# Layer-normed windowed attention followed by a four-bit-rounded SiLU-gated feed-forward block

A Trainium2 kernel in raw Bass for eight cores, and a series of changes to it. Each change is traced through the code, then its result is given.

`attention` walks chunks of 512 tokens and eight head pairs per chunk: TensorE projects Q, K and V, `scores` fills PSUM from `PS_S`, VectorE takes row maxima, ScalarE exponentiates, DMA transposes turn the probabilities, and `weighted` multiplies them by V. Between these steps the generator `rounding` rounds the feed-forward weights to a block-scaled four-bit grid and stores them in DRAM. After `c.fence()`, `ffn` loads these weights transposed, rounds the activations in pairs of slices inside `step`, and adds the residual. Two wide SBUF tensors, `bfar` and `far`, hold all ring slots at fixed column offsets. Each engine has one counting semaphore and each DMA slot its own; a `Line` emits a wait only for a count that its engine has not passed yet.

## The inputs

The reference program's inputs, by name, type and shape, before any split over the cores:

~~~text
L0_attn_x: float32 [32, 2048, 1024]
L0_attn_wq: float32 [1024, 1024]
L0_attn_wkv: float32 [1024, 2048]
L0_attn_wo: float32 [1024, 1024]
L0_attn_bo: float32 [1024]
L0_ffn_w_gate: float32 [2816, 1024]
L0_ffn_w_up: float32 [2816, 1024]
L0_ffn_w_down: float32 [1024, 2816]
~~~

## The kernel

This version passes the check below.

~~~python
import numpy as np
import ml_dtypes
from contextlib import ExitStack
import concourse.bass as bass
import concourse.mybir as mybir
from concourse.bass_utils import run_bass_kernel_spmd
F32 = mybir.dt.float32
BF16 = mybir.dt.bfloat16
AF = mybir.ActivationFunctionType
ALU = mybir.AluOpType
AX = mybir.AxisListType
NCORES = 8
SEQ = 2048
DM = 1024
H = 16
W = 128
FI = 2816
CHUNK = 512
PAIRS = H // 2
CPS = SEQ // CHUNK
A_WQ = 0
A_WK = 8192
A_WV = 16384
A_WO = 24576
A_XNT = 32768
A_QZ = A_XNT + 2 * 4096
A_KR = A_QZ + 2 * 1024
A_VR = A_KR + 8 * 1024
VSLOTS = 9
A_VZ = A_VR + VSLOTS * 1040
A_P = A_VZ + 1040
A_PT = A_P + 4 * 1024
A_AO = A_PT + 4 * 1024
A_AOT = A_AO + 4 * 256
A_XN = A_AOT + 2 * 4096
A_JNK = A_XN + 2 * 1024
A_R = A_JNK + 1024
A_WOUT = A_R + 2 * 512
A_ZK = A_WOUT + 2 * 512
A_END = A_ZK + 128
WGQ = 0
WUQ = 22528
WDQ = 45056
F_XQT = 67584
F_XQ = F_XQT + 3 * 1024
F_HQ = F_XQ + 1024
F_HQT = F_HQ + 2 * FI
F_R = F_HQT + 2 * FI
F_END = F_R + 2 * 512
NBF = max(A_END, F_END)
Q_V = 0
Q_W = 1024
Q_S = 2048
Q_AM = 3072
Q_SC = Q_AM + 128
Q_RC = Q_SC + 256
LN = Q_RC + 128
NM = LN + 64
RS = NM + 16
EXPO = RS + 8
OV = EXPO + 8
B_XL = OV
B_XR = B_XL + 2 * 1024
B_WX = B_XR + 2 * 1024
B_BO = B_WX + 2 * 512
G_SG = OV
G_H = G_SG + 1024
G_HX = G_H + 1024
G_X1 = G_HX + 1024
G_XR = G_X1 + 2 * 1024
NF32 = max(B_BO + 1024, G_XR + 2 * 1024)
PS_D = 0
PS_AV = 1024
PS_S = 2048
LO_C = 1.15 * 4194304.0
SQ_K = float(np.sqrt(0.18 * 4194304.0))
SHRINK = -(1.0 - 2.0 ** -21)
SLICES = [(j * 512, min(512, FI - j * 512)) for j in range((FI + 511) // 512)]
NS = len(SLICES)
DOWN_K = [0, 0, 6, 6, 5, 5]
ENGS = ("sync", "scalar", "vector", "tensor", "gpsimd")
class Sem:
    def __init__(self, nc, es, name):
        self.h = es.enter_context(nc.semaphore(name))
        self.name = name
        self.n = 0
    def take(self, k=1):
        self.n += k
        return self.n
class Prog:
    def __init__(self, nc):
        self.nc = nc
        self.streams = {e: [] for e in ENGS}
    def on(self, eng, fn):
        self.streams[eng].append(fn)
    def emit(self):
        with self.nc.Block() as b:
            for eng, part in (("sync", b.sync), ("scalar", b.scalar), ("vector", b.vector),
                              ("tensor", b.tensor), ("gpsimd", b.gpsimd)):
                fns = self.streams[eng]
                part(lambda e, fns=fns: [f(e) for f in fns])
class Line:
    def __init__(self, prog, eng, sem, inline):
        self.prog, self.eng, self.sem, self.inline = prog, eng, sem, inline
        self.passed = {}
    def step(self, fn, after=()):
        n = self.sem.take(1)
        need = self.fresh(after)
        sem, inline = self.sem, self.inline
        def run(e):
            held = need[-1:] if inline else []
            for s, k in need[:len(need) - len(held)]:
                e.wait_ge(s.h, k)
            ins = fn(e)
            for s, k in held:
                ins.wait_op(s.h, k, "sem-ge")
            ins.then_inc(sem.h, 1)
        self.prog.on(self.eng, run)
        return (sem, n)
    def dma(self, fn, slot, after=()):
        n = slot.take(16)
        need = self.fresh(after)
        def run(e):
            for s, k in need:
                e.wait_ge(s.h, k)
            fn(e).then_inc(slot.h, 16)
        self.prog.on(self.eng, run)
        return (slot, n)
    def hold(self, after):
        need = self.fresh(after)
        self.prog.on(self.eng, lambda e: [e.wait_ge(s.h, k) for s, k in need])
    def fresh(self, after):
        need = []
        for tok in after:
            if tok is not None and self.passed.get(tok[0].name, 0) < tok[1]:
                self.passed[tok[0].name] = tok[1]
                need.append(tok)
        return need
class Core:
    def __init__(self, nc, es):
        self.nc, self.es = nc, es
        self.prog = Prog(nc)
        self.pe = Line(self.prog, "tensor", Sem(nc, es, "s_pe"), False)
        self.act = Line(self.prog, "scalar", Sem(nc, es, "s_act"), True)
        self.dve = Line(self.prog, "vector", Sem(nc, es, "s_dve"), True)
        self.pool = Line(self.prog, "gpsimd", Sem(nc, es, "s_pool"), False)
        self.sp = Line(self.prog, "sync", Sem(nc, es, "s_sp"), False)
        self.lines = (self.pe, self.act, self.dve, self.pool, self.sp)
        self.slots = []
        self.bfar = es.enter_context(nc.sbuf_tensor("bfar", [128, NBF], BF16))
        self.far = es.enter_context(nc.sbuf_tensor("far", [128, NF32], F32))
        self.ps = es.enter_context(nc.psum_tensor("ps", [128, 4096], F32))
        self.mask = es.enter_context(nc.sbuf_tensor("mask_sb", [W, W], BF16))
        self.ident = es.enter_context(nc.sbuf_tensor("ident_sb", [W, W], BF16))
    def ring(self, name, n):
        made = [Sem(self.nc, self.es, f"{name}{i}") for i in range(n)]
        self.slots += made
        return made
    def b(self, off, dims, part=0, np_=128):
        return bass.AP(self.bfar, part * NBF + off, [[NBF, np_]] + dims)
    def f(self, off, dims):
        return bass.AP(self.far, off, [[NF32, 128]] + dims)
    def p(self, col, dims, part=0, np_=128):
        return bass.AP(self.ps, part * 4096 + col, [[4096, np_]] + dims)
    def fence(self):
        tokens = [(ln.sem, ln.sem.n) for ln in self.lines if ln.sem.n]
        tokens += [(s, s.n) for s in self.slots if s.n]
        for ln in self.lines:
            ln.hold(tokens)
class Quant:
    def __init__(self, core, r_off):
        self.c, self.r_off = core, r_off
        self.sq, self.v, self.r = {}, {}, {}
        self.tmp = {}
    def amax(self, g, src, nw, after):
        c, nb = self.c, nw // 16
        self.tmp[g] = c.dve.step(lambda e: e.tensor_reduce(
            out=c.f(Q_AM + (g % 3) * 32, [[1, nb], [1, 1]]), in_=src,
            axis=AX.X, op=ALU.max, apply_absolute_value=True), after)
    def scale(self, g, nw):
        c, nb = self.c, nw // 16
        self.tmp[g] = c.dve.step(lambda e: e.tensor_scalar(
            out=c.f(Q_SC + (g % 3) * 32, [[1, nb]]), in0=c.f(Q_AM + (g % 3) * 32, [[1, nb]]),
            scalar1=1.0 / 6.0, scalar2=1e-12, op0=ALU.mult, op1=ALU.max), [self.tmp[g]])
    def recip(self, g, nw):
        c, nb = self.c, nw // 16
        self.tmp[g] = c.dve.step(lambda e: e.reciprocal(
            out=c.f(Q_RC + (g % 3) * 32, [[1, nb]]),
            in_=c.f(Q_SC + (g % 3) * 32, [[1, nb]])), [self.tmp[g]])
    def ratio(self, g, src, nw):
        c, nb = self.c, nw // 16
        self.v[g] = c.dve.step(lambda e: e.scalar_tensor_tensor(
            out=c.f(Q_V + (g % 2) * 512, [[16, nb], [1, 16]]), in0=src, scalar=SHRINK,
            in1=c.f(Q_RC + (g % 3) * 32, [[1, nb], [0, 16]]),
            op0=ALU.mult, op1=ALU.mult), [self.sq.get(g - 2), self.tmp[g]])
    def square(self, g, nw):
        c = self.c
        self.sq[g] = c.act.step(lambda e: e.activation(
            out=c.f(Q_W + (g % 2) * 512, [[1, nw]]), in_=c.f(Q_V + (g % 2) * 512, [[1, nw]]),
            func=AF.Square, scale=SQ_K), [self.r.get(g - 2), self.v[g]])
    def shift(self, g, nw):
        c = self.c
        self.tmp[g] = c.dve.step(lambda e: e.scalar_tensor_tensor(
            out=c.f(Q_S, [[1, nw]]), in0=c.f(Q_W + (g % 2) * 512, [[1, nw]]), scalar=LO_C,
            in1=c.f(Q_V + (g % 2) * 512, [[1, nw]]), op0=ALU.add, op1=ALU.add),
            [self.r.get(g - 1), self.sq[g]])
    def round(self, g, nw):
        c = self.c
        self.r[g] = c.dve.step(lambda e: e.scalar_tensor_tensor(
            out=c.b(self.r_off + (g % 2) * 512, [[1, nw]]),
            in0=c.f(Q_W + (g % 2) * 512, [[1, nw]]), scalar=LO_C, in1=c.f(Q_S, [[1, nw]]),
            op0=ALU.add, op1=ALU.subtract), [self.tmp[g]])
    def put(self, g, dst, nw, after):
        c, nb = self.c, nw // 16
        return c.dve.step(lambda e: e.tensor_tensor(
            out=dst, in0=c.b(self.r_off + (g % 2) * 512, [[16, nb], [1, 16]]),
            in1=c.f(Q_SC + (g % 3) * 32, [[1, nb], [0, 16]]), op=ALU.mult),
            list(after) + [self.r[g]])
def ln_scalars(c, base, col, n, stats):
    def col8(i):
        return c.f(base + i * 8 + col, [[1, n]])
    sm, ssq, rstd, bias, nm, t1, ve = (col8(i) for i in range(7))
    half = c.f(EXPO, [[1, n]])
    tok = c.pool.step(lambda e: e.tensor_scalar(
        out=nm, in0=sm, scalar1=-1.0 / DM, scalar2=None, op0=ALU.mult), stats)
    tok = c.pool.step(lambda e: e.tensor_tensor(out=t1, in0=nm, in1=nm, op=ALU.mult), [tok])
    tok2 = c.pool.step(lambda e: e.tensor_scalar(
        out=ve, in0=ssq, scalar1=1.0 / DM, scalar2=None, op0=ALU.mult), [])
    tok = c.pool.step(lambda e: e.tensor_tensor(out=ve, in0=ve, in1=t1, op=ALU.subtract),
                      [tok, tok2])
    tok = c.pool.step(lambda e: e.tensor_scalar(
        out=ve, in0=ve, scalar1=0.0, scalar2=1e-5, op0=ALU.max, op1=ALU.add), [tok])
    tok = c.pool.step(lambda e: e.tensor_tensor(out=rstd, in0=ve, in1=half, op=ALU.pow), [tok])
    tok = c.pool.step(lambda e: e.tensor_tensor(out=t1, in0=rstd, in1=rstd, op=ALU.mult), [tok])
    tok = c.pool.step(lambda e: e.tensor_tensor(out=t1, in0=t1, in1=ve, op=ALU.mult), [tok])
    tok = c.pool.step(lambda e: e.tensor_scalar(
        out=t1, in0=t1, scalar1=-0.5, scalar2=1.5, op0=ALU.mult, op1=ALU.add), [tok])
    tok = c.pool.step(lambda e: e.tensor_tensor(out=rstd, in0=rstd, in1=t1, op=ALU.mult), [tok])
    return c.pool.step(lambda e: e.tensor_tensor(out=bias, in0=nm, in1=rstd, op=ALU.mult),
                       [tok])
def attention(c, d, n_tok):
    pe, act, dve, pool, sp = c.pe, c.act, c.dve, c.pool, c.sp
    n_chunks = n_tok // CHUNK
    n_units = n_chunks * PAIRS
    n_tiles = n_tok // 128
    s_wv = c.ring("a_wv", 2)
    s_wk = c.ring("a_wk", 4)
    s_wq = c.ring("a_wq", 4)
    s_c = c.ring("a_c", 4)
    s_x = c.ring("a_x", 4)
    s_xr = c.ring("a_xr", 2)
    s_xnt = c.ring("a_xnt", 2)
    s_pt = c.ring("a_pt", 4)
    s_aot = c.ring("a_aot", 4)
    s_x1 = c.ring("a_x1", 2)
    s_wx = c.ring("a_wx", 2)
    s_wout = c.ring("a_wout", 2)
    t_x, t_xn, t_xnt, t_stat, t_lnp = {}, {}, {}, {}, {}
    t_k, t_qe, t_ke, t_ve = {}, {}, {}, {}
    t_sim, t_max, t_exp, t_pt, t_av, t_norm, t_aot = {}, {}, {}, {}, {}, {}, {}
    t_xr, t_xb, t_res, t_x1, t_wo = {}, {}, {}, {}, {}
    def xl(T, at=0):
        base = B_XR + (T - 2) * DM if T in (2, 3) else B_XL + (T % 2) * DM
        return c.f(base, [[1, DM]])
    def load_x(T):
        sem = s_x[T] if T in (2, 3) else s_x[T % 2]
        free = t_xn.get(T - 4 if T in (4, 5) else T - 2) if T >= 4 else None
        t_x[T] = sp.dma(lambda e: e.dma_start(
            out=xl(T), in_=d["x"][T * 128:(T + 1) * 128, :]), sem, [free])
    def load_w(off, src, col0, ncol, pitch, sem):
        return pool.dma(lambda e: e.dma_start(
            out=c.b(off, [[DM, 8], [1, ncol]]),
            in_=bass.AP(src.tensor, col0, [[pitch, 128], [pitch * 128, 8], [1, ncol]])), sem)
    def load_wv(h):
        return load_w(A_WV + h * 512, d["wkv"], DM + h * 512, 512, 2 * DM, s_wv[h])
    def load_wk(i):
        return load_w(A_WK + i * 256, d["wkv"], i * 256, 256, 2 * DM, s_wk[i])
    def load_wq(i):
        return load_w(A_WQ + i * 256, d["wq"], i * 256, 256, DM, s_wq[i])
    t_wv, t_wk, t_wq = {}, {}, {}
    for T in range(4):
        load_x(T)
    t_mask = sp.dma(lambda e: e.dma_start(out=c.mask[:], in_=d["mask"]), s_c[0])
    t_ident = sp.dma(lambda e: e.dma_start(out=c.ident[:], in_=d["ident"]), s_c[1])
    t_wv[0] = load_wv(0)
    for i in range(2):
        t_wk[i] = load_wk(i)
        t_wq[i] = load_wq(i)
    t_wv[1] = load_wv(1)
    for i in range(2, 4):
        t_wk[i] = load_wk(i)
        t_wq[i] = load_wq(i)
    t_bo = pool.dma(lambda e: e.dma_start(
        out=c.f(B_BO, [[1, DM]]), in_=bass.AP(d["bo"].tensor, 0, [[0, 128], [1, DM]])), s_c[2])
    t_wo_w = load_w(A_WO, d["wo"], 0, DM, DM, s_c[3])
    for off, size in ((A_QZ, 2048), (A_ZK, 128), (A_VZ, 1040)):
        t_zero = dve.step(lambda e, off=off, size=size: e.memset(c.b(off, [[1, size]]), 0.0))
    t_half = dve.step(lambda e: e.memset(c.f(EXPO, [[1, 8]]), -0.5))
    t_const = dve.step(lambda e: e.memset(
        c.b(A_VR + 64, [[65, (VSLOTS + 1) * 16], [1, 1]]), 1.0), [t_zero])
    pool.hold([t_half])
    def square_sum(T):
        col = T % 4
        t_stat[T] = act.step(lambda e: e.activation(
            out=c.b(A_JNK, [[1, DM]]), in_=xl(T), func=AF.Square,
            accum_out=c.f(LN + 8 + col, [[1, 1]])),
            [t_lnp.get(T - 4), t_stat.get(T - 1), t_x[T]])
    def plain_sum(T):
        col = T % 4
        t_stat[T] = act.step(lambda e: e.activation(
            out=c.b(A_JNK, [[1, DM]]), in_=xl(T), func=AF.Copy,
            accum_out=c.f(LN + col, [[1, 1]])), [t_stat[T]])
    def scalars(T):
        tok = ln_scalars(c, LN, T % 4, 2, [t_xn.get(T - 4), t_xn.get(T - 3), t_stat[T], t_stat[T + 1]])
        t_lnp[T] = t_lnp[T + 1] = tok
    def normalize(T):
        sl, col = T % 2, T % 4
        t_xn[T] = act.step(lambda e: e.activation(
            out=c.b(A_XN + sl * DM, [[1, DM]]), in_=xl(T),
            func=AF.Identity, bias=c.f(LN + 24 + col, [[1, 1]]),
            scale=c.f(LN + 16 + col, [[1, 1]])), [t_xnt.get(T - 2), t_lnp[T]])
    def turn_x(T):
        cc, t = T // 4, T % 4
        t_xnt[T] = sp.dma(lambda e: e.dma_start_transpose(
            out=c.b(A_XNT + (cc % 2) * 4096 + t * 128, [[512, 8], [1, 128]]),
            in_=c.b(A_XN + (T % 2) * DM, [[1, DM]])), s_xnt[T % 2],
            [t_k.get((cc - 2) * 8 + 7), t_xn[T]])
    def turn_x_pe(T):
        t, col = T % 4, PS_S + (T % 2) * 1024
        def fn(e):
            for k in range(8):
                ins = e.matmul(c.p(col + k * 128, [[1, 128]]),
                               c.b(A_XN + (T % 2) * DM + k * 128, [[1, 128]]), c.ident[:],
                               start=True, stop=True)
            return ins
        tok = pe.step(fn, [t_ident, t_xnt.get(T - 2), t_xn[T]])
        t_xnt[T] = dve.step(lambda e: e.tensor_copy(
            out=c.b(A_XNT + t * 128, [[512, 8], [1, 128]]),
            in_=c.p(col, [[128, 8], [1, 128]])), [tok])
    bank_free = [None, None]
    count = [0]
    def group(lhs, rhs, after):
        bank = count[0] % 2
        count[0] += 1
        col = PS_D + bank * 512
        def fn(e):
            for k in range(8):
                ins = e.matmul(c.p(col, [[1, 512]]), lhs(k), rhs(k),
                               start=(k == 0), stop=(k == 7))
            return ins
        return bank, col, pe.step(fn, list(after) + [bank_free[bank]])
    def xnt_tokens(cc):
        return [t_xnt[cc * 4 + t] for t in range(4)]
    def proj_q(n):
        cc, p = n // 8, n % 8
        xo = A_XNT + (cc % 2) * 4096
        bank, col, tok = group(lambda k: c.b(A_WQ + k * DM + p * 128, [[1, 128]]),
                               lambda k: c.b(xo + k * 512, [[1, 512]]),
                               [t_wq[p // 2]] + xnt_tokens(cc))
        return lambda: evac_q(n, bank, col, tok)
    def evac_q(n, bank, col, tok):
        for j in range(2):
            t_qe[n] = act.step(lambda e, j=j: e.activation(
                out=c.b(A_QZ + (n % 2) * 1024 + j * 512, [[1, 512]], j * 64, 64),
                in_=c.p(col, [[1, 512]], j * 64, 64), func=AF.Copy, scale=0.125),
                [t_const, t_sim.get((n - 2, 1)), tok])
        bank_free[bank] = t_qe[n]
    def proj_k(n):
        cc, p = n // 8, n % 8
        xo = A_XNT + (cc % 2) * 4096
        bank, col, tok = group(lambda k: c.b(A_WK + k * DM + p * 128, [[1, 128]]),
                               lambda k: c.b(xo + k * 512, [[1, 512]]),
                               [t_wk[p // 2]] + xnt_tokens(cc))
        t_k[n] = tok
        t_ke[n] = bank_free[bank] = dve.step(lambda e: e.tensor_copy(
            out=c.b(A_KR + p * 1024 + (cc % 2) * 512, [[1, 512]]), in_=c.p(col, [[1, 512]])),
            [t_sim.get((n - 8, 0)), t_sim.get((n - 16, 1)), tok])
    def proj_v(T, half):
        cc, t = T // 4, T % 4
        xo = A_XNT + (cc % 2) * 4096
        bank, col, tok = group(lambda k: c.b(xo + k * 512 + t * 128, [[1, 128]]),
                               lambda k: c.b(A_WV + k * DM + half * 512, [[1, 512]]),
                               [t_wv[half], t_xnt[T]])
        return lambda: evac_v(T, half, bank, col, tok)
    def evac_v(T, half, bank, col, tok):
        after = T - VSLOTS + 1
        old = t_av[(after // 4 * 8 + 7, after % 4 // 2)] if after > 0 else None
        t_ve[(T, half)] = bank_free[bank] = act.step(lambda e: e.activation(
            out=c.b(A_VR + (T % VSLOTS) * 1040 + half * 520, [[65, 8], [1, 64]]),
            in_=c.p(col, [[64, 8], [1, 64]]), func=AF.Copy), [old, t_const, tok])
    def proj_o(T, half):
        cc, t = T // 4, T % 4
        ao = A_AOT + (cc % 2) * 4096
        bank, col, tok = group(lambda k: c.b(ao + k * 512 + t * 128, [[1, 128]]),
                               lambda k: c.b(A_WO + k * DM + half * 512, [[1, 512]]),
                               [t_wo_w] + [t_aot[(cc * 8 + k, t // 2)] for k in range(8)])
        t_wo[(T, half)] = tok
        xr = c.f(B_XR + (T % 2) * DM + half * 512, [[1, 512]])
        t_res[(T, half)] = bank_free[bank] = dve.step(lambda e: e.tensor_tensor(
            out=xr, in0=xr, in1=c.p(col, [[1, 512]]), op=ALU.add), [t_xb[T], tok])
        if half == 1:
            t_x1[T] = pool.dma(lambda e: e.dma_start(
                out=d["x1s"][T * 128:(T + 1) * 128, :],
                in_=c.f(B_XR + (T % 2) * DM, [[1, DM]])), s_x1[T % 2], [t_res[(T, 1)]])
    def load_xr(T):
        t_xr[T] = sp.dma(lambda e: e.dma_start(
            out=c.f(B_XR + (T % 2) * DM, [[1, DM]]),
            in_=d["x"][T * 128:(T + 1) * 128, :]), s_xr[T % 2],
            [t_x1[T - 2] if T >= 2 else t_xn[T + 2]])
    def add_bo(T):
        xr = c.f(B_XR + (T % 2) * DM, [[1, DM]])
        t_xb[T] = pool.step(lambda e: e.tensor_tensor(
            out=xr, in0=xr, in1=c.f(B_BO, [[1, DM]]), op=ALU.add), [t_bo, t_xr[T]])
    def order(n, w):
        swapped = w == 0 and (n // 8) % CPS != 0 and (n // 8) % 2 == 0
        return (128, 0) if swapped else (0, 128)
    def scores(n, hf):
        cc, p = n // 8, n % 8
        kb = A_KR + p * 1024
        qb = A_QZ + (n % 2) * 1024
        def fn(e):
            for wi in range(2):
                w = 2 * hf + wi
                col = PS_S + (2 * hf + wi) * 512
                here = (cc % 2) * 512 + w * 128
                for j in range(2):
                    lhs = c.b(qb + j * 512 + w * 128, [[1, 128]])
                    out = col + j * 256
                    if w == 0 and cc % CPS == 0:
                        e.matmul(c.p(out, [[1, 128]]), lhs, c.b(A_ZK, [[1, 128]]),
                                 start=(j == 0), stop=False)
                        e.matmul(c.p(out + 128, [[1, 128]]), lhs, c.b(kb + here, [[1, 128]]),
                                 start=False, stop=False)
                    elif here == 0:
                        e.matmul(c.p(out, [[1, 256]]), lhs, c.b(kb, [[896, 2], [1, 128]]),
                                 start=(j == 0), stop=False)
                    else:
                        e.matmul(c.p(out, [[1, 256]]), lhs, c.b(kb + here - 128, [[1, 256]]),
                                 start=(j == 0), stop=False)
                ins = e.matmul(c.p(col + order(n, w)[1], [[256, 2], [1, 128]]), c.mask[:],
                               bass.AP(c.ident, 0, [[W, 128], [0, 2], [1, 128]]),
                               start=False, stop=True)
            return ins
        t_sim[(n, hf)] = pe.step(fn, [t_const, t_mask, t_ident, t_qe[n], t_ke[n],
                                      t_exp.get((n - 1, hf))])
    def rowmax(n, hf):
        s = (2 * n + hf) % 4
        t_max[(n, hf)] = dve.step(lambda e: e.tensor_reduce(
            out=c.f(NM + s * 4, [[1, 4], [1, 1]]),
            in_=c.p(PS_S + hf * 1024, [[256, 4], [1, 256]]),
            axis=AX.X, op=ALU.max, negate=True), [t_exp.get((n - 2, hf)), t_sim[(n, hf)]])
    def expo(n, hf, ks):
        s = (2 * n + hf) % 4
        for i in ks:
            t_exp[(n, hf)] = act.step(lambda e, i=i: e.activation(
                out=c.b(A_P + s * 1024 + i * 256, [[1, 256]]),
                in_=c.p(PS_S + hf * 1024 + i * 256, [[1, 256]]), func=AF.Exp,
                bias=c.f(NM + s * 4 + i, [[1, 1]]), scale=1.0),
                [t_pt.get((n - 2, hf)), t_max[(n, hf)]])
    def turn_p(n, hf):
        s = (2 * n + hf) % 4
        t_pt[(n, hf)] = sp.dma(lambda e: e.dma_start_transpose(
            out=c.b(A_PT + s * 1024, [[128, 8], [1, 128]]),
            in_=c.b(A_P + s * 1024, [[1, 1024]])), s_pt[s],
            [t_av.get((n - 2, hf)), t_exp[(n, hf)]])
    def weighted(n, hf):
        cc, p = n // 8, n % 8
        s = (2 * n + hf) % 4
        col = PS_AV + hf * 512
        vh = (2 * p) // 8
        tiles = [cc * 4 + 2 * hf + k for k in (-1, 0, 1)]
        vtok = [t_ve[(T, vh)] for T in tiles if T >= cc // CPS * CPS * 4]
        def fn(e):
            for wi in range(2):
                w = 2 * hf + wi
                T = cc * 4 + w
                cur = A_VR + (T % VSLOTS) * 1040
                prev = A_VR + ((T - 1) % VSLOTS) * 1040
                if w == 0 and cc % CPS == 0:
                    prev = A_VZ
                at = order(n, w)
                for j in range(2):
                    i = wi * 2 + j
                    hcol = (2 * p + j) * 65
                    pt = A_PT + s * 1024 + i * 256
                    e.matmul(c.p(col + i * 65, [[1, 65]]), c.b(pt + at[0], [[1, 128]]),
                             c.b(prev + hcol, [[1, 65]]), start=True, stop=False)
                    ins = e.matmul(c.p(col + i * 65, [[1, 65]]), c.b(pt + at[1], [[1, 128]]),
                                   c.b(cur + hcol, [[1, 65]]), start=False, stop=True)
            return ins
        t_av[(n, hf)] = pe.step(fn, vtok + [t_norm.get((n - 1, hf)), t_pt[(n, hf)]])
    def divide(n, hf):
        s = (2 * n + hf) % 4
        col = PS_AV + hf * 512
        tok = dve.step(lambda e: e.reciprocal(
            out=c.f(RS + hf * 4, [[1, 4], [1, 1]]), in_=c.p(col + 64, [[65, 4], [1, 1]])),
            [t_norm.get((n - 1, hf)), t_av[(n, hf)]])
        t_norm[(n, hf)] = dve.step(lambda e: e.tensor_tensor(
            out=c.b(A_AO + s * 256, [[64, 4], [1, 64]]), in0=c.p(col, [[65, 4], [1, 64]]),
            in1=c.f(RS + hf * 4, [[1, 4], [0, 64]]), op=ALU.mult),
            [t_aot.get((n - 2, hf)), tok])
    def turn_ao(n, hf):
        cc, p = n // 8, n % 8
        s = (2 * n + hf) % 4
        free = t_wo.get((cc * 4 - 5, 1))
        t_aot[(n, hf)] = sp.dma(lambda e: e.dma_start_transpose(
            out=c.b(A_AOT + (cc % 2) * 4096 + p * 512 + hf * 256, [[128, 2], [1, 128]]),
            in_=c.b(A_AO + s * 256, [[1, 256]])), s_aot[s], [free, t_norm[(n, hf)]])
    jobs = []
    for src, dst, rows, cols in ((d["wgate"], d["wgqs"], FI, DM), (d["wup"], d["wuqs"], FI, DM),
                                 (d["wdown"], d["wdqs"], DM, FI)):
        for i in range(rows // 128):
            for at in range(0, cols, 512):
                jobs.append((src, dst, i * 128, at, min(512, cols - at), cols))
    q = Quant(c, A_R)
    t_wx, t_wq_out, t_wst = {}, {}, {}
    def load_wx(g):
        src, _, r0, at, nw, cols = jobs[g]
        t_wx[g] = sp.dma(lambda e: e.dma_start(
            out=c.f(B_WX + (g % 2) * 512, [[1, nw]]),
            in_=src[r0:r0 + 128, at:at + nw]), s_wx[g % 2], [q.v.get(g - 2)])
    squares = []
    def rounding():
        load_wx(0)
        load_wx(1)
        for g in range(len(jobs) + 1):
            cur, prev = g < len(jobs), g >= 1
            if cur:
                nw = jobs[g][4]
                src = c.f(B_WX + (g % 2) * 512, [[16, nw // 16], [1, 16]])
                q.amax(g, src, nw, [t_wx[g]])
                yield
            if prev:
                src_, dst, r0, at, pw, _ = jobs[g - 1]
                if squares:
                    squares.pop()()
                q.shift(g - 1, pw)
                yield
            if cur:
                q.scale(g, nw)
            if prev:
                q.round(g - 1, pw)
                yield
            if cur:
                q.recip(g, nw)
            if prev:
                so = (g - 1) % 2
                tok = q.put(g - 1, c.b(A_WOUT + so * 512, [[16, pw // 16], [1, 16]]), pw,
                            [t_wst.get(g - 3)])
                t_wst[g - 1] = pool.dma(lambda e, so=so, dst=dst, r0=r0, at=at, pw=pw: e.dma_start(
                    out=dst[r0:r0 + 128, at:at + pw],
                    in_=c.b(A_WOUT + so * 512, [[1, pw]])), s_wout[so], [tok])
                yield
            if cur:
                q.ratio(g, src, nw)
                squares.append(lambda g=g, nw=nw: q.square(g, nw))
                if g + 2 < len(jobs):
                    load_wx(g + 2)
                yield
    passes = rounding()
    total = len(jobs) * 5
    done = [0]
    def fill(share):
        while done[0] < share * total and done[0] <= total + 8:
            done[0] += 1
            if next(passes, "end") == "end":
                break
    def flush():
        while squares:
            squares.pop()()
    for T in (0, 1):
        square_sum(T)
        plain_sum(T)
    scalars(0)
    for T in (2, 3):
        square_sum(T)
        plain_sum(T)
    scalars(2)
    for T in range(4):
        normalize(T)
        turn_x_pe(T)
        if T < 2:
            load_x(T + 4)
    for T in range(4):
        proj_v(T, 0)()
    later = proj_q(0)
    later()
    proj_k(0)
    for T in (4, 5):
        square_sum(T)
        plain_sum(T)
    scalars(4)
    for T in (4, 5):
        normalize(T)
        turn_x(T)
        load_x(T + 2)
    for T in (6, 7):
        square_sum(T)
        plain_sum(T)
    scalars(6)
    head = 0.03
    fill(head)
    for n in range(n_units + 1):
        cc, p = n // 8, n % 8
        live = n < n_units
        nxt = n + 1 < n_units
        more = live and cc + 1 < n_chunks
        base1, base2 = (cc + 1) * 4, (cc + 2) * 4
        ahead = live and base2 < n_tiles
        def upto(part):
            fill(head + (1 - head) * min(1.0, (n + part) / (n_units - 2)))
        extra = []
        if more and p in (0, 1, 4, 5):
            T = base1 + {0: 0, 1: 1, 4: 2, 5: 3}[p]
            extra = [(proj_v, T, 0), (proj_v, T, 1)]
        if live and p in (2, 3, 6, 7) and cc >= 1:
            T = base1 - 8 + {2: 0, 3: 1, 6: 2, 7: 3}[p]
            extra = [(proj_o, T, 0), (proj_o, T, 1)]
        if p in (2, 3) and cc == 0:
            extra = [(proj_v, 2 * p - 4, 1), (proj_v, 2 * p - 3, 1)]
        first = second = None
        if ahead and p in (2, 3, 6, 7):
            T = base2 + {2: 0, 3: 1, 6: 2, 7: 3}[p]
            first, second = (lambda T=T: square_sum(T)), (lambda T=T: plain_sum(T))
        if ahead and p in (4, 5):
            first = lambda T=base2 + p - 4: normalize(T)
        if more and p in (0, 1):
            first = lambda T=base1 + 2 + p: normalize(T)
        if live:
            scores(n, 0)
            rowmax(n, 0)
        if nxt:
            later = proj_q(n + 1)
        flush()
        upto(0.2)
        if live:
            expo(n, 0, (0, 1))
        if nxt:
            later()
        if n >= 1:
            weighted(n - 1, 0)
            divide(n - 1, 0)
        if live:
            expo(n, 0, (2, 3))
            turn_p(n, 0)
        if n >= 1:
            turn_ao(n - 1, 0)
        if first:
            first()
        upto(0.4)
        if nxt:
            proj_k(n + 1)
        if live:
            scores(n, 1)
            rowmax(n, 1)
        flush()
        later = None
        if extra:
            later = extra[0][0](*extra[0][1:])
        upto(0.6)
        if live:
            expo(n, 1, (0, 1))
        if later:
            later()
        if n >= 1:
            weighted(n - 1, 1)
            divide(n - 1, 1)
        if live:
            expo(n, 1, (2, 3))
            turn_p(n, 1)
        if n >= 1:
            turn_ao(n - 1, 1)
        upto(0.8)
        if extra:
            later = extra[1][0](*extra[1][1:])
            if later:
                later()
        if second:
            second()
        if more and p in (0, 1):
            turn_x(base1 + 2 + p)
        if ahead and p in (0, 1):
            load_x(base2 + p)
        if ahead and p in (4, 5):
            load_x(base2 + p - 2)
        if ahead and p in (3, 7):
            scalars(base2 + (0 if p == 3 else 2))
        if ahead and p == 7:
            turn_x(base2)
            turn_x(base2 + 1)
        if live and p in (0, 1, 4, 5) and cc >= 1:
            T = base1 - 8 + {0: 0, 1: 1, 4: 2, 5: 3}[p]
            load_xr(T)
            add_bo(T)
        upto(1.0)
    fill(2.0)
    for T in range(n_tiles - 4, n_tiles):
        load_xr(T)
        add_bo(T)
        for half in range(2):
            proj_o(T, half)
def ffn(c, d, n_tiles):
    pe, act, dve, pool, sp = c.pe, c.act, c.dve, c.pool, c.sp
    s_wg = c.ring("f_wg", NS)
    s_wu = c.ring("f_wu", NS)
    s_wd = c.ring("f_wd", NS)
    s_xqt = c.ring("f_xqt", 3)
    s_hqt = c.ring("f_hqt", 2)
    s_x1 = c.ring("f_x1", 2)
    s_xr = c.ring("f_xr", 2)
    s_out = c.ring("f_out", 2)
    t_wg, t_wu, t_wd = {}, {}, {}
    t_x1, t_stat, t_lnp, t_app = {}, {}, {}, {}
    t_xqt, t_hqt, t_xr, t_out = {}, {}, {}, {}
    t_gate, t_up, t_down = {}, {}, {}
    t_silu, t_h, t_res = {}, {}, {}
    def load_w(j):
        ns, nw = SLICES[j]
        t_wg[j] = sp.dma(lambda e: e.dma_start_transpose(
            out=c.b(WGQ + ns, [[FI, 8], [1, nw]]), in_=d["wgqs"][ns:ns + nw, :]), s_wg[j])
        t_wu[j] = sp.dma(lambda e: e.dma_start_transpose(
            out=c.b(WUQ + ns, [[FI, 8], [1, nw]]), in_=d["wuqs"][ns:ns + nw, :]), s_wu[j])
    def load_wd(j):
        lo = sum(DOWN_K[:j])
        nk = DOWN_K[j]
        t_wd[j] = sp.dma(lambda e: e.dma_start_transpose(
            out=c.b(WDQ + lo * DM, [[DM, nk], [1, DM]]),
            in_=d["wdqs"][:, lo * 128:(lo + nk) * 128]), s_wd[j])
    def load_x1(t):
        t_x1[t] = sp.dma(lambda e: e.dma_start(
            out=c.f(G_X1 + (t % 2) * DM, [[1, DM]]),
            in_=d["x1s"][t * 128:(t + 1) * 128, :]), s_x1[t % 2], [t_app.get((t - 2, 1))])
    def stats(t):
        x1 = c.f(G_X1 + (t % 2) * DM, [[1, DM]])
        dump = c.f(G_HX, [[1, DM]])
        tok = act.step(lambda e: e.activation(
            out=dump, in_=x1, func=AF.Square,
            accum_out=c.f(LN + 8 + t % 2, [[1, 1]])),
            [t_lnp.get(t - 2), hx_free[0], t_stat.get(t - 1), t_x1[t]])
        hx_free[0] = t_stat[t] = act.step(lambda e: e.activation(
            out=dump, in_=x1, func=AF.Copy,
            accum_out=c.f(LN + t % 2, [[1, 1]])), [tok])
    def scalars(t):
        t_lnp[t] = ln_scalars(c, LN, t % 2, 1, [t_app.get((t - 2, 1)), t_stat[t]])
    def turn_xq(t):
        t_xqt[t] = sp.dma(lambda e: e.dma_start_transpose(
            out=c.b(F_XQT + (t % 3) * DM, [[128, 8], [1, 128]]),
            in_=c.b(F_XQ, [[1, DM]])), s_xqt[t % 3],
            [t_up.get((t - 3, NS - 1)), done_q[("x", t, 1)]])
    def turn_hq(t):
        sl = t % 2
        t_hqt[t] = sp.dma(lambda e: e.dma_start_transpose(
            out=c.b(F_HQT + sl * FI, [[128, 22], [1, 128]]),
            in_=c.b(F_HQ + sl * FI, [[1, FI]])), s_hqt[sl],
            [t_down.get(t - 2), done_q[("h", t, NS - 1)]])
    def load_xr(t):
        t_xr[t] = sp.dma(lambda e: e.dma_start(
            out=c.f(G_XR + (t % 2) * DM, [[1, DM]]),
            in_=d["x1s"][t * 128:(t + 1) * 128, :]), s_xr[t % 2], [t_out.get(t - 2)])
    def proj(t, j, woff, wtok, col, after):
        ns, nw = SLICES[j]
        xo = F_XQT + (t % 3) * DM
        def fn(e):
            for k in range(8):
                ins = e.matmul(c.p(col, [[1, nw]]), c.b(xo + k * 128, [[1, 128]]),
                               c.b(woff + k * FI + ns, [[1, nw]]),
                               start=(k == 0), stop=(k == 7))
            return ins
        return pe.step(fn, [wtok[j], t_xqt[t]] + list(after))
    def down(t, j):
        lo = sum(DOWN_K[:j])
        col = 3072
        ho = F_HQT + (t % 2) * FI
        def fn(e):
            for k in range(lo, lo + DOWN_K[j]):
                for half in range(2):
                    ins = e.matmul(c.p(col + half * 512, [[1, 512]]),
                                   c.b(ho + k * 128, [[1, 128]]),
                                   c.b(WDQ + k * DM + half * 512, [[1, 512]]),
                                   start=(k == 0), stop=(k == 21))
            return ins
        t_down[t] = pe.step(fn, [t_wd[j], t_hqt[t], t_res.get(t - 1)])
    done_v, done_r, done_sq, done_q = {}, {}, {}, {}
    pairs = []
    free_h, hx_free = [None, None], [None]
    def width(sl):
        return SLICES[sl[2]][1] if sl[0] == "h" else 512
    def source(sl, i, nw, blocked):
        base = (G_H if sl[0] == "h" else G_HX) + i * 512
        return c.f(base, [[16, nw // 16], [1, 16]] if blocked else [[1, nw]])
    def gate_up(t, j):
        nw = SLICES[j][1]
        i = t * NS + j
        t_gate[i] = proj(t, j, WGQ, t_wg, (i % 2) * 512, [t_silu.get(i - 2)])
        t_silu[i] = act.step(lambda e: e.activation(
            out=c.f(G_SG + (i % 2) * 512, [[1, nw]]), in_=c.p((i % 2) * 512, [[1, nw]]),
            func=AF.Silu), [t_h.get(i - 2), t_gate[i]])
        t_up[(t, j)] = proj(t, j, WUQ, t_wu, 1024 + (i % 4) * 512, [t_h.get(i - 4)])
    def apply_ln(t):
        for j in range(2):
            t_app[(t, j)] = act.step(lambda e, j=j: e.activation(
                out=c.f(G_HX + j * 512, [[1, 512]]),
                in_=c.f(G_X1 + (t % 2) * DM + j * 512, [[1, 512]]),
                func=AF.Identity, bias=c.f(LN + 24 + t % 2, [[1, 1]]),
                scale=c.f(LN + 16 + t % 2, [[1, 1]])), [hx_free[0], t_lnp[t]])
    def squares():
        for i, sl in enumerate(pairs[-1]):
            nw = width(sl)
            done_sq[sl] = act.step(lambda e, i=i, nw=nw: e.activation(
                out=c.f(Q_W + i * 512, [[1, nw]]), in_=c.f(Q_V + i * 512, [[1, nw]]),
                func=AF.Square, scale=SQ_K),
                [done_r.get(pairs[-2][i]) if len(pairs) > 1 else None, done_v[sl]])
    def step(pair):
        k = len(pairs)
        prev = pairs[-1] if pairs else ()
        am, sc, rc = Q_AM + (k % 2) * 64, Q_SC + (k % 4) * 64, Q_RC + (k % 2) * 64
        nbs = [width(sl) // 16 for sl in pair]
        free_am = done_v.get(pairs[-2][-1]) if k >= 2 and pairs[-2] else None
        tok = {}
        for i, sl in enumerate(pair):
            kind, t, j = sl
            if kind == "h":
                n, nw = t * NS + j, width(sl)
                t_h[n] = tok[i] = dve.step(lambda e, n=n, i=i, nw=nw, sl=sl: e.tensor_tensor(
                    out=source(sl, i, nw, False), in0=c.f(G_SG + (n % 2) * 512, [[1, nw]]),
                    in1=c.p(1024 + (n % 4) * 512, [[1, nw]]), op=ALU.mult),
                    [free_h[i], t_silu[n], t_up[(t, j)]])
            else:
                tok[i] = t_app[(t, j)]
        for i, sl in enumerate(pair):
            tok[i] = dve.step(lambda e, i=i, sl=sl: e.tensor_reduce(
                out=c.f(am + i * 32, [[1, nbs[i]], [1, 1]]),
                in_=source(sl, i, nbs[i] * 16, True),
                axis=AX.X, op=ALU.max, apply_absolute_value=True), [free_am, tok[i]])
        if pair:
            nb = sum(nbs)
            last = done_q.get(pairs[-4][-1]) if k >= 4 else None
            tok_s = dve.step(lambda e: e.tensor_scalar(
                out=c.f(sc, [[1, nb]]), in0=c.f(am, [[1, nb]]), scalar1=1.0 / 6.0,
                scalar2=1e-12, op0=ALU.mult, op1=ALU.max), [last, tok[0], tok[1]])
            tok_r = dve.step(lambda e: e.reciprocal(
                out=c.f(rc, [[1, nb]]), in_=c.f(sc, [[1, nb]])), [tok_s])
        shifted = {}
        for i, sl in enumerate(prev):
            nw = width(sl)
            shifted[i] = dve.step(lambda e, i=i, nw=nw: e.scalar_tensor_tensor(
                out=c.f(Q_S + i * 512, [[1, nw]]), in0=c.f(Q_W + i * 512, [[1, nw]]),
                scalar=LO_C, in1=c.f(Q_V + i * 512, [[1, nw]]), op0=ALU.add, op1=ALU.add),
                [done_r.get(pairs[-2][i]) if k >= 2 else None, done_sq[sl]])
        for i, sl in enumerate(prev):
            nw = width(sl)
            free = done_q.get(pairs[-2][i]) if k >= 2 else None
            done_r[sl] = dve.step(lambda e, i=i, nw=nw: e.scalar_tensor_tensor(
                out=c.b(F_R + i * 512, [[1, nw]]), in0=c.f(Q_W + i * 512, [[1, nw]]),
                scalar=LO_C, in1=c.f(Q_S + i * 512, [[1, nw]]), op0=ALU.add, op1=ALU.subtract),
                [free, shifted[i]])
        for i, sl in enumerate(pair):
            done_v[sl] = dve.step(lambda e, i=i, sl=sl: e.scalar_tensor_tensor(
                out=c.f(Q_V + i * 512, [[16, nbs[i]], [1, 16]]),
                in0=source(sl, i, nbs[i] * 16, True), scalar=SHRINK,
                in1=c.f(rc + i * 32, [[1, nbs[i]], [0, 16]]), op0=ALU.mult, op1=ALU.mult),
                [done_sq.get(prev[i]) if prev else None, shifted.get(i), tok_r])
            if sl[0] == "h":
                free_h[i] = done_v[sl]
            else:
                hx_free[0] = done_v[sl]
        for i, sl in enumerate(prev):
            kind, t, j = sl
            pb = width(sl) // 16
            psc = Q_SC + ((k - 1) % 4) * 64 + i * 32
            if kind == "h":
                dst, held = F_HQ + (t % 2) * FI + j * 512, t_hqt.get(t - 2)
            else:
                dst, held = F_XQ + j * 512, t_xqt.get(t - 1)
            done_q[sl] = pool.step(lambda e, i=i, dst=dst, psc=psc, pb=pb: e.tensor_tensor(
                out=c.b(dst, [[16, pb], [1, 16]]), in0=c.b(F_R + i * 512, [[16, pb], [1, 16]]),
                in1=c.f(psc, [[1, pb], [0, 16]]), op=ALU.mult),
                [held, done_r[prev[-1]], done_v[pair[-1]] if pair else None])
        if prev:
            kind, t, j = prev[-1]
            if kind == "x":
                turn_xq(t)
            elif j == NS - 1:
                turn_hq(t)
        pairs.append(tuple(pair))
    def residual(t):
        sl = t % 2
        xr = c.f(G_XR + sl * DM, [[1, DM]])
        t_res[t] = dve.step(lambda e: e.tensor_tensor(
            out=xr, in0=xr, in1=c.p(3072, [[1, DM]]), op=ALU.add), [t_xr[t], t_down[t]])
        t_out[t] = pool.dma(lambda e: e.dma_start(
            out=d["out"][t * 128:(t + 1) * 128, :], in_=xr), s_out[sl], [t_res[t]])
    def x_pair(t):
        return (("x", t, 0), ("x", t, 1))
    load_x1(0)
    load_x1(1)
    for j in range(NS):
        load_w(j)
    for t in range(2):
        stats(t)
        scalars(t)
    apply_ln(0)
    step(x_pair(0))
    load_x1(2)
    stats(2)
    scalars(2)
    squares()
    apply_ln(1)
    step(x_pair(1))
    load_x1(3)
    for t in range(n_tiles + 3):
        if 0 <= t - 2 < n_tiles:
            load_xr(t - 2)
        live = t < n_tiles
        back = 0 <= t - 2 < n_tiles
        if live:
            gate_up(t, 0)
            gate_up(t, 1)
        if t - 3 >= 0:
            residual(t - 3)
        if t <= n_tiles:
            squares()
            step((("h", t, 0), ("h", t, 1)) if live else ())
        if t + 3 < n_tiles:
            stats(t + 3)
            scalars(t + 3)
        if t + 2 < n_tiles:
            apply_ln(t + 2)
            if t + 4 < n_tiles:
                load_x1(t + 4)
        if live:
            gate_up(t, 2)
        if t == 0:
            for k in range(2, NS):
                load_wd(k)
        if back:
            down(t - 2, 2)
        if t + 2 < n_tiles:
            squares()
            step(x_pair(t + 2))
        if live:
            gate_up(t, 3)
        if back:
            down(t - 2, 3)
        if live:
            squares()
            step((("h", t, 2), ("h", t, 3)))
        for j in (4, 5):
            if live:
                gate_up(t, j)
            if back:
                down(t - 2, j)
        if live:
            squares()
            step((("h", t, 4), ("h", t, 5)))
    pool.hold([(s, s.n) for s in s_out])
def build_program(n_seq):
    n_tok = n_seq * SEQ
    nc = bass.Bass("TRN2", target_bir_lowering=False)
    d = {}
    for name, shape in (("x", [n_tok, DM]), ("wq", [DM, DM]), ("wkv", [DM, 2 * DM]),
                        ("wo", [DM, DM]), ("bo", [1, DM]), ("wgate", [FI, DM]),
                        ("wup", [FI, DM]), ("wdown", [DM, FI])):
        d[name] = nc.dram_tensor(name, shape, F32, kind="ExternalInput").ap()
    d["mask"] = nc.dram_tensor("mask01", [W, W], BF16, kind="ExternalInput").ap()
    d["ident"] = nc.dram_tensor("ident", [W, W], BF16, kind="ExternalInput").ap()
    d["out"] = nc.dram_tensor("out", [n_tok, DM], F32, kind="ExternalOutput").ap()
    d["x1s"] = nc.dram_tensor("x1s", [n_tok, DM], F32).ap()
    d["wgqs"] = nc.dram_tensor("wgqs", [FI, DM], BF16).ap()
    d["wuqs"] = nc.dram_tensor("wuqs", [FI, DM], BF16).ap()
    d["wdqs"] = nc.dram_tensor("wdqs", [DM, FI], BF16).ap()
    with ExitStack() as es:
        c = Core(nc, es)
        attention(c, d, n_tok)
        c.fence()
        ffn(c, d, n_tok // 128)
        c.fence()
        c.prog.emit()
    return nc
def _mask01():
    jc = np.arange(W)[:, None]
    i = np.arange(W)[None, :]
    return np.where(i >= jc, 0.0, -30000.0).astype(ml_dtypes.bfloat16)
def _ident():
    return np.eye(W, dtype=ml_dtypes.bfloat16)
def kernel(L0_attn_x, L0_attn_wq, L0_attn_wkv, L0_attn_wo, L0_attn_bo,
           L0_ffn_w_gate, L0_ffn_w_up, L0_ffn_w_down):
    x = np.ascontiguousarray(np.asarray(L0_attn_x, dtype=np.float32))
    B, N, D = x.shape
    n_seq = B // NCORES
    shards = x.reshape(NCORES, n_seq * N, D)
    wq = np.ascontiguousarray(np.asarray(L0_attn_wq, dtype=np.float32))
    wkv = np.ascontiguousarray(np.asarray(L0_attn_wkv, dtype=np.float32))
    wo = np.ascontiguousarray(np.asarray(L0_attn_wo, dtype=np.float32))
    bo = np.ascontiguousarray(
        np.asarray(L0_attn_bo, dtype=np.float32)).reshape(1, DM)
    wg = np.ascontiguousarray(np.asarray(L0_ffn_w_gate, dtype=np.float32))
    wu = np.ascontiguousarray(np.asarray(L0_ffn_w_up, dtype=np.float32))
    wd = np.ascontiguousarray(np.asarray(L0_ffn_w_down, dtype=np.float32))
    m01 = _mask01()
    idn = _ident()
    nc = build_program(n_seq)
    in_maps = [{"x": shards[i], "wq": wq, "wkv": wkv, "wo": wo, "bo": bo,
                "wgate": wg, "wup": wu, "wdown": wd, "mask01": m01,
                "ident": idn}
               for i in range(NCORES)]
    res = run_bass_kernel_spmd(nc, in_maps, core_ids=list(range(NCORES)))
    out = np.concatenate([np.asarray(r["out"]) for r in res.results], axis=0)
    return out.reshape(B, N, D).astype(np.float32)
~~~

## The check

Each version is built for the chip and then run in the instruction-level simulator with its race detector on. The run must end, and the outputs must be finite and agree with the reference within bounds. A version can fail by a data race (a PSUM bank conflict among them), a semaphore race, a deadlock, NaN or inf, wrong values, a read of memory that it has not written, or a refusal by the build. The simulator fills memory that was never written with NaN and refuses most reads of bytes that still belong to an earlier tile.

## Change 1, to the kernel above

~~~diff
--- before.py
+++ after.py
@@ -24,7 +24,7 @@
 A_WO = 24576
 A_XNT = 32768
 A_QZ = A_XNT + 2 * 4096
-A_KR = A_QZ + 2 * 1024
+A_KR = A_QZ + 2 * 512
 A_VR = A_KR + 8 * 1024
 VSLOTS = 9
 A_VZ = A_VR + VSLOTS * 1040
@@ -293,7 +293,7 @@
     t_bo = pool.dma(lambda e: e.dma_start(
         out=c.f(B_BO, [[1, DM]]), in_=bass.AP(d["bo"].tensor, 0, [[0, 128], [1, DM]])), s_c[2])
     t_wo_w = load_w(A_WO, d["wo"], 0, DM, DM, s_c[3])
-    for off, size in ((A_QZ, 2048), (A_ZK, 128), (A_VZ, 1040)):
+    for off, size in ((A_ZK, 128), (A_VZ, 1040)):
         t_zero = dve.step(lambda e, off=off, size=size: e.memset(c.b(off, [[1, size]]), 0.0))
     t_half = dve.step(lambda e: e.memset(c.f(EXPO, [[1, 8]]), -0.5))
     t_const = dve.step(lambda e: e.memset(
@@ -359,12 +359,9 @@
                                [t_wq[p // 2]] + xnt_tokens(cc))
         return lambda: evac_q(n, bank, col, tok)
     def evac_q(n, bank, col, tok):
-        for j in range(2):
-            t_qe[n] = act.step(lambda e, j=j: e.activation(
-                out=c.b(A_QZ + (n % 2) * 1024 + j * 512, [[1, 512]], j * 64, 64),
-                in_=c.p(col, [[1, 512]], j * 64, 64), func=AF.Copy, scale=0.125),
-                [t_const, t_sim.get((n - 2, 1)), tok])
-        bank_free[bank] = t_qe[n]
+        t_qe[n] = bank_free[bank] = act.step(lambda e: e.activation(
+            out=c.b(A_QZ + (n % 2) * 512, [[1, 512]]), in_=c.p(col, [[1, 512]]),
+            func=AF.Copy, scale=0.125), [t_sim.get((n - 2, 1)), tok])
     def proj_k(n):
         cc, p = n // 8, n % 8
         xo = A_XNT + (cc % 2) * 4096
@@ -417,27 +414,31 @@
     def scores(n, hf):
         cc, p = n // 8, n % 8
         kb = A_KR + p * 1024
-        qb = A_QZ + (n % 2) * 1024
+        qb = A_QZ + (n % 2) * 512
         def fn(e):
             for wi in range(2):
                 w = 2 * hf + wi
-                col = PS_S + (2 * hf + wi) * 512
                 here = (cc % 2) * 512 + w * 128
                 for j in range(2):
-                    lhs = c.b(qb + j * 512 + w * 128, [[1, 128]])
-                    out = col + j * 256
+                    def half(off, dims, j=j):
+                        return c.b(off, dims, j * 64, 64)
+                    lhs = half(qb + w * 128, [[1, 128]])
+                    out = PS_S + (2 * hf + j) * 512 + wi * 256
                     if w == 0 and cc % CPS == 0:
-                        e.matmul(c.p(out, [[1, 128]]), lhs, c.b(A_ZK, [[1, 128]]),
-                                 start=(j == 0), stop=False)
-                        e.matmul(c.p(out + 128, [[1, 128]]), lhs, c.b(kb + here, [[1, 128]]),
+                        e.matmul(c.p(out, [[1, 128]]), lhs, half(A_ZK, [[1, 128]]),
+                                 start=True, stop=False)
+                        e.matmul(c.p(out + 128, [[1, 128]]), lhs, half(kb + here, [[1, 128]]),
                                  start=False, stop=False)
                     elif here == 0:
-                        e.matmul(c.p(out, [[1, 256]]), lhs, c.b(kb, [[896, 2], [1, 128]]),
-                                 start=(j == 0), stop=False)
+                        e.matmul(c.p(out, [[1, 256]]), lhs, half(kb, [[896, 2], [1, 128]]),
+                                 start=(wi == 0), stop=False)
                     else:
-                        e.matmul(c.p(out, [[1, 256]]), lhs, c.b(kb + here - 128, [[1, 256]]),
-                                 start=(j == 0), stop=False)
-                ins = e.matmul(c.p(col + order(n, w)[1], [[256, 2], [1, 128]]), c.mask[:],
+                        e.matmul(c.p(out, [[1, 256]]), lhs, half(kb + here - 128, [[1, 256]]),
+                                 start=(wi == 0), stop=False)
+            at = [order(n, 2 * hf + wi)[1] for wi in range(2)]
+            for j in range(2):
+                col = PS_S + (2 * hf + j) * 512
+                ins = e.matmul(c.p(col + at[0], [[256 + at[1] - at[0], 2], [1, 128]]), c.mask[:],
                                bass.AP(c.ident, 0, [[W, 128], [0, 2], [1, 128]]),
                                start=False, stop=True)
             return ins
@@ -482,7 +483,7 @@
                 for j in range(2):
                     i = wi * 2 + j
                     hcol = (2 * p + j) * 65
-                    pt = A_PT + s * 1024 + i * 256
+                    pt = A_PT + s * 1024 + (j * 2 + wi) * 256
                     e.matmul(c.p(col + i * 65, [[1, 65]]), c.b(pt + at[0], [[1, 128]]),
                              c.b(prev + hcol, [[1, 65]]), start=True, stop=False)
                     ins = e.matmul(c.p(col + i * 65, [[1, 65]]), c.b(pt + at[1], [[1, 128]]),
~~~

The change packs both heads of a Q pair into one 512-column slot of `A_QZ`, scores each head with a 64-row matmul, and gives each head its own PSUM bank. Two things are to be checked: whether the `start` flags in `scores` clear each bank exactly once before its sums accumulate, and whether `weighted` reads each block of `A_PT` for the head and window that `scores` placed there.

In `scores` the target is `out = PS_S + (2 * hf + j) * 512 + wi * 256`, so each head has one bank: 4 and 5 for `hf` 0, 6 and 7 for `hf` 1. Only the first matmul at `wi` 0 has the start flag. The Trainium skill, "PSUM — Partial Sum Buffer", states that it clears the bits of the whole bank, and that unflagged matmuls overwrite where a bit is clear and add where it is set. The zero-key partner at `out + 128` and the `wi` 1 matmul therefore overwrite. The mask matmul adds at columns 128 and 384, or 0 and 384 when `order` swaps. Each bank is cleared once. The heads use different row groups, which may run together, but each writes its own bank.

The banks hold 256-column blocks numbered `2 * j + wi`. `expo` writes the exponentials of block `i` to `A_P + s * 1024 + i * 256`, and `turn_p` keeps that offset in `A_PT`. `weighted` reads `(j * 2 + wi) * 256` with V at head `2 * p + j`, so block and head match. Its output stays at `col + i * 65` with `i = wi * 2 + j`, which leaves both heads of a window side by side for `turn_ao`.

Verdict: it passes the check.

Result: the version passed the check.

## Change 2, to the kernel above

~~~diff
--- before.py
+++ after.py
@@ -831,7 +831,7 @@
             tok[i] = dve.step(lambda e, i=i, sl=sl: e.tensor_reduce(
                 out=c.f(am + i * 32, [[1, nbs[i]], [1, 1]]),
                 in_=source(sl, i, nbs[i] * 16, True),
-                axis=AX.X, op=ALU.max, apply_absolute_value=True), [free_am, tok[i]])
+                axis=AX.X, op=ALU.max, apply_absolute_value=True), [tok[i]])
         if pair:
             nb = sum(nbs)
             last = done_q.get(pairs[-4][-1]) if k >= 4 else None
@@ -846,7 +846,7 @@
             shifted[i] = dve.step(lambda e, i=i, nw=nw: e.scalar_tensor_tensor(
                 out=c.f(Q_S + i * 512, [[1, nw]]), in0=c.f(Q_W + i * 512, [[1, nw]]),
                 scalar=LO_C, in1=c.f(Q_V + i * 512, [[1, nw]]), op0=ALU.add, op1=ALU.add),
-                [done_r.get(pairs[-2][i]) if k >= 2 else None, done_sq[sl]])
+                [done_sq[sl]])
         for i, sl in enumerate(prev):
             nw = width(sl)
             free = done_q.get(pairs[-2][i]) if k >= 2 else None
~~~

The change removes the `free_am` wait from the `tensor_reduce` in `step` and the `done_r` wait from the addition that fills `Q_S`. Two things are to be checked: whether the remaining waits order each write of `Q_AM` after the earlier reads of the same half, and whether they order each write of `Q_S` after the preceding rounding has read it.

Step `k` writes `am = Q_AM + (k % 2) * 64` by `tensor_reduce`, and its only reader is the `tensor_scalar` named `tok_s` of that step. Both run on VectorE, whose queue is a strict FIFO. The `reciprocal` of step `k` waits on `tok_s`, and the reduction of step `k + 2` stands behind it, so the read has finished before the half is written again. `free_am` also stood before the reuse of `Q_RC`. There the `tensor_scalar` of step `k + 2` waits on `tok[1]`, a count of `s_dve` that includes every earlier VectorE step, `done_v` of step `k` among them.

`Q_S + i * 512` is written in step `k` and read by the rounding `done_r` of that step. The addition of step `k + 1` waits on `done_sq[sl]`, a ScalarE square that `squares()` issues between the two steps. At that call `pairs[-2]` is the pair just rounded in step `k`, and the square waits on `done_r.get(pairs[-2][i])` for the same `i`. The square's count is reached only after the rounding has incremented `s_dve`, so the overwrite follows the read.

Verdict: it passes the check.

Result: the version passed the check.

## Change 3, to the kernel above

~~~diff
--- before.py
+++ after.py
@@ -293,7 +293,7 @@
     t_bo = pool.dma(lambda e: e.dma_start(
         out=c.f(B_BO, [[1, DM]]), in_=bass.AP(d["bo"].tensor, 0, [[0, 128], [1, DM]])), s_c[2])
     t_wo_w = load_w(A_WO, d["wo"], 0, DM, DM, s_c[3])
-    for off, size in ((A_QZ, 2048), (A_ZK, 128), (A_VZ, 1040)):
+    for off, size in ((A_ZK, 128), (A_VZ, 1040)):
         t_zero = dve.step(lambda e, off=off, size=size: e.memset(c.b(off, [[1, size]]), 0.0))
     t_half = dve.step(lambda e: e.memset(c.f(EXPO, [[1, 8]]), -0.5))
     t_const = dve.step(lambda e: e.memset(
~~~

The change drops the memset of the 2048 columns at `A_QZ` and keeps those of `A_ZK` and `A_VZ`. Two things are to be checked: whether every partition of `A_QZ` that `scores` reads as `lhs` has been written with the value the product needs, and whether `t_zero` and `t_const` still cover the remaining memsets for their readers.

`evac_q` writes head `j` into its own 512-column block with `j * 64, 64` as partition start and count: partitions 0 to 63 for `j` 0 and 64 to 127 for `j` 1. `scores` takes `lhs = c.b(qb + j * 512 + w * 128, [[1, 128]])` with the default `np_=128`, so it reads all 128 partitions. The K operand carries both heads along the partitions, so the other 64 rows of `lhs` must be zero. The dropped memset was their only writer before `ffn`: `A_XNT` ends where `A_QZ` begins at 40960, and `A_KR` starts at 43008. The first matmul of `scores(0, 0)` with `j` 0 reads partitions 64 to 127 of that block, which nothing has written. Later products would multiply these bytes by the other head's K rows.

The loop now issues two memsets, and `t_zero` is that of `A_VZ`. `t_const` waits on it, and its `s_dve` count includes both. `scores` waits on `t_const` before reading `A_ZK`, and TensorE passes that wait before any `weighted` reads `A_VZ`. These readers remain covered; the unwritten half of `A_QZ` is what ends the run.

Verdict: it reads memory that it has not written, or goes out of bounds.

Result: the version read memory that it had not written, or went out of bounds.

~~~text
RuntimeError: Attempt to read data for sbuf tensor bfar (id: 6) accessed memory that's partially uninitialized
~~~

## Change 4, on top of change 1

~~~diff
--- before.py
+++ after.py
@@ -150,7 +150,8 @@
         self.bfar = es.enter_context(nc.sbuf_tensor("bfar", [128, NBF], BF16))
         self.far = es.enter_context(nc.sbuf_tensor("far", [128, NF32], F32))
         self.ps = es.enter_context(nc.psum_tensor("ps", [128, 4096], F32))
-        self.mask = es.enter_context(nc.sbuf_tensor("mask_sb", [W, W], BF16))
+        self.mask = es.enter_context(nc.sbuf_tensor("mask_sb", [W, 2 * W], BF16))
+        self.pair = es.enter_context(nc.sbuf_tensor("pair_sb", [W, 2 * W], BF16))
         self.ident = es.enter_context(nc.sbuf_tensor("ident_sb", [W, W], BF16))
     def ring(self, name, n):
         made = [Sem(self.nc, self.es, f"{name}{i}") for i in range(n)]
@@ -246,7 +247,7 @@
     s_wv = c.ring("a_wv", 2)
     s_wk = c.ring("a_wk", 4)
     s_wq = c.ring("a_wq", 4)
-    s_c = c.ring("a_c", 4)
+    s_c = c.ring("a_c", 5)
     s_x = c.ring("a_x", 4)
     s_xr = c.ring("a_xr", 2)
     s_xnt = c.ring("a_xnt", 2)
@@ -281,6 +282,7 @@
     for T in range(4):
         load_x(T)
     t_mask = sp.dma(lambda e: e.dma_start(out=c.mask[:], in_=d["mask"]), s_c[0])
+    t_pair = sp.dma(lambda e: e.dma_start(out=c.pair[:], in_=d["pair"]), s_c[4])
     t_ident = sp.dma(lambda e: e.dma_start(out=c.ident[:], in_=d["ident"]), s_c[1])
     t_wv[0] = load_wv(0)
     for i in range(2):
@@ -436,13 +438,16 @@
                         e.matmul(c.p(out, [[1, 256]]), lhs, half(kb + here - 128, [[1, 256]]),
                                  start=(wi == 0), stop=False)
             at = [order(n, 2 * hf + wi)[1] for wi in range(2)]
-            for j in range(2):
-                col = PS_S + (2 * hf + j) * 512
-                ins = e.matmul(c.p(col + at[0], [[256 + at[1] - at[0], 2], [1, 128]]), c.mask[:],
-                               bass.AP(c.ident, 0, [[W, 128], [0, 2], [1, 128]]),
-                               start=False, stop=True)
+            for rows in range(2):
+                for j in range(2):
+                    col = PS_S + (2 * hf + j) * 512
+                    base = j * 64 * 2 * W + rows * W
+                    ins = e.matmul(c.p(col + at[0], [[256 + at[1] - at[0], 2], [1, 128]]),
+                                   bass.AP(c.mask, base, [[2 * W, 64], [1, 128]]),
+                                   bass.AP(c.pair, base, [[2 * W, 64], [0, 2], [1, 128]]),
+                                   start=False, stop=(rows == 1))
             return ins
-        t_sim[(n, hf)] = pe.step(fn, [t_const, t_mask, t_ident, t_qe[n], t_ke[n],
+        t_sim[(n, hf)] = pe.step(fn, [t_const, t_mask, t_pair, t_qe[n], t_ke[n],
                                       t_exp.get((n - 1, hf))])
     def rowmax(n, hf):
         s = (2 * n + hf) % 4
@@ -963,7 +968,8 @@
                         ("wo", [DM, DM]), ("bo", [1, DM]), ("wgate", [FI, DM]),
                         ("wup", [FI, DM]), ("wdown", [DM, FI])):
         d[name] = nc.dram_tensor(name, shape, F32, kind="ExternalInput").ap()
-    d["mask"] = nc.dram_tensor("mask01", [W, W], BF16, kind="ExternalInput").ap()
+    d["mask"] = nc.dram_tensor("mask01", [W, 2 * W], BF16, kind="ExternalInput").ap()
+    d["pair"] = nc.dram_tensor("pair", [W, 2 * W], BF16, kind="ExternalInput").ap()
     d["ident"] = nc.dram_tensor("ident", [W, W], BF16, kind="ExternalInput").ap()
     d["out"] = nc.dram_tensor("out", [n_tok, DM], F32, kind="ExternalOutput").ap()
     d["x1s"] = nc.dram_tensor("x1s", [n_tok, DM], F32).ap()
@@ -1000,9 +1006,11 @@
     wd = np.ascontiguousarray(np.asarray(L0_ffn_w_down, dtype=np.float32))
     m01 = _mask01()
     idn = _ident()
+    def halves(a):
+        return np.tile(np.concatenate([a[:64], a[64:]], axis=1), (2, 1))
     nc = build_program(n_seq)
     in_maps = [{"x": shards[i], "wq": wq, "wkv": wkv, "wo": wo, "bo": bo,
-                "wgate": wg, "wup": wu, "wdown": wd, "mask01": m01,
+                "wgate": wg, "wup": wu, "wdown": wd, "mask01": halves(m01), "pair": halves(idn),
                 "ident": idn}
                for i in range(NCORES)]
     res = run_bass_kernel_spmd(nc, in_maps, core_ids=list(range(NCORES)))
~~~

The change splits the mask product into two 64-row matmuls per head, with operands from a rearranged `c.mask` and a new `c.pair`. Two things are to be checked: whether row groups that may run together in `scores` always write different PSUM banks, and whether the layout from `halves` makes the two products at `base` sum to the full mask for each head.

With `PS_S` at 2048, head `j` of half `hf` owns bank `4 + 2 * hf + j`. The score matmuls take both operands through `half` at partition `j * 64`. In the mask product, `base = j * 64 * 2 * W + rows * W` is partition `j * 64`, column `rows * 128`, and the same `j` picks `col`. Within `scores`, partitions 0 to 63 thus feed only banks 4 and 6, and partitions 64 to 127 only banks 5 and 7. The two values of `rows` for one bank use one row group, so different row groups never share a bank.

`halves` joins `a[:64]` and `a[64:]` along columns and tiles the result twice. Partitions `r` and `r + 64` both hold row `r` in columns 0 to 127 and row `r + 64` in columns 128 to 255. `rows` 0 contributes keys 0 to 63 and `rows` 1 keys 64 to 127, so the sum is the whole mask for either head. `t_pair` has `s_c[4]` to itself and stands in the wait list of `scores`.

A partition needs 167936 bytes for `bfar`, 43392 for `far` and 1280 for the constants: 212608, under 208 KiB.

Verdict: it passes the check.

Result: the version passed the check.

## Change 5, on top of change 4

~~~diff
--- before.py
+++ after.py
@@ -24,7 +24,7 @@
 A_WO = 24576
 A_XNT = 32768
 A_QZ = A_XNT + 2 * 4096
-A_KR = A_QZ + 2 * 512
+A_KR = A_QZ + 2 * 1024
 A_VR = A_KR + 8 * 1024
 VSLOTS = 9
 A_VZ = A_VR + VSLOTS * 1040
~~~

The change reserves 2 * 1024 columns for `A_QZ` again, moving `A_KR` and every later attention offset up by 1024. Two things are to be checked: whether `bfar` at the resulting `NBF` fits in a partition of SBUF beside `far`, `mask`, `pair` and `ident`, and whether `evac_q` and `scores` agree on their slots and read none of the unwritten columns.

`A_KR` moves to 43008 and carries the later offsets with it, so `A_ZK` is 84128 and `A_END` 84256. `F_END` is 83968, hence `NBF` becomes 84256, and `bfar` takes 168512 bytes per partition. `NF32` is 10848 through `G_XR + 2 * 1024`, so `far` takes 43392. `mask` and `pair` are 256 bf16 columns each, 512 bytes apiece, and `ident` takes 256. The sum is 213184 bytes. The Trainium skill, "SBUF — State Buffer", states 224 KiB active per partition less 16 KiB of DMA-descriptor scratch, which is 212992 bytes. `Core.__init__` allocates `bfar`, `far`, `mask`, `pair`, `ident` in that order. After `mask`, 212416 bytes are taken and no more than 576 remain, while `pair` and `ident` ask for 768. In the version it starts from, `F_END` set `NBF`, and the sum was 212608.

`evac_q` writes at `A_QZ + (n % 2) * 512` and `scores` reads from the same expression. Both use only the first 1024 of the 2048 columns; the rest is neither written nor read in `attention`. The slots agree, but allocation runs out of SBUF before any instruction is emitted.

Verdict: the build refuses it.

Result: the version was refused by the build.

~~~text
AssertionError: ran out of SBUF while allocating tensor pair_sb (dt.bfloat16[128, 256]); need 512B, have 416B (base=228928, top=229344)
  line 1011, in kernel: nc = build_program(n_seq)
  line 980, in build_program: c = Core(nc, es)
  line 154, in __init__: self.pair = es.enter_context(nc.sbuf_tensor("pair_sb", [W, 2 * W], BF16))
~~~
